# A change to a kernel

A Trainium2 kernel in raw Bass. Each change is traced through the code before it is run; then its result is given, and at the end why.

## The inputs

From the reference program:

~~~python
kernel_name = 'mk_xattn_ffn_d1_seqx_r4_b780c4'
~~~

The reference program's inputs, by name, type and shape:

~~~text
x: float32 [1, 2048, 256]
ctx_1024: float32 [1, 1601, 256]
L0_xattn_Wq: float32 [256, 256]
L0_xattn_bq: float32 [256]
L0_xattn_Wk: float32 [256, 256]
L0_xattn_bk: float32 [256]
L0_xattn_Wv: float32 [256, 256]
L0_xattn_bv: float32 [256]
L0_xattn_Wo: float32 [256, 256]
L0_xattn_bo: float32 [256]
L0_ffn_w1: float32 [1024, 256]
L0_ffn_b1: float32 [1024]
L0_ffn_w2: float32 [256, 1024]
L0_ffn_b2: float32 [256]
~~~

## The kernel

This version passes the check below. Parts that the changes do not touch are left out, as marked.

~~~python
from contextlib import ExitStack
import numpy as np
import concourse.bass as bass
from concourse import mybir
F32 = mybir.dt.float32
BF16 = mybir.dt.bfloat16
F32R = mybir.dt.float32r
ALU = mybir.AluOpType
ACT = mybir.ActivationFunctionType
AX = mybir.AxisListType
P = 128
D = 256
DC = D // P
T = 2048
S = 1601
F = 1024
FB = F // P
BANK = 512
TOPK = 32
ROUNDS = TOPK // 8
TILES = T // P
PAIRS = TILES // 2
SB = -(-S // P)
S_LAST = S - (SB - 1) * P
SC = -(-S // BANK)
S_EVEN = S + S % 2
WIDTH = S // SC - S // SC % 2
CHUNKS = [(c * WIDTH, WIDTH if c < SC - 1 else S - c * WIDTH) for c in range(SC)]
QUADS = [(g, min(g + 4, SB)) for g in range(0, SB, 4)]
NT = len(QUADS)
DV = D + 1
SCALE = float(D) ** -0.5
EPS = 1e-5
LOWEST = -3.4028234e38
MAGIC = 12582912.0
PIECE = 50
PIECES = S // PIECE
CAND = 8 * PIECES
FULL = 1 + TOPK
CTX_PIECE = 4
NCTX = -(-SB // 2)
TOPK_STEPS = 2 * ROUNDS - 1
DEPTH = (2, 4, 6, 8)
ROW1, ROW2, X2S = 7, 7, 5
LAST_ROUND = PAIRS + 2
WARM = 30
def build(nc, x, ctx, Wq, bq, Wk, bk, Wv, bv, Wo, bo, w1, b1, w2, b2, out):
    x_rows = x.rearrange("a t d -> (a t) d")
    out_rows = out.rearrange("a t d -> (a t) d")
    ctx_rows = ctx.rearrange("a s d -> (a s) d")
    with ExitStack() as stack:
        def sb(name, shape, dt=F32):
            return stack.enter_context(nc.sbuf_tensor(name, shape, dt))
        def sem(name):
            return stack.enter_context(nc.semaphore(name))
        score = [stack.enter_context(nc.psum_tensor(f"score{c}", [P, BANK], F32)) for c in range(SC)]
        banks = [stack.enter_context(nc.psum_tensor(f"bank{k}", [P, BANK], F32)) for k in range(4)]
        EARLY, TURN, RESULT = (0, 1, 2, 3), (0, 1), (2, 3)
        with ExitStack() as early:
            def early_sb(name, shape, dt=F32):
                return early.enter_context(nc.sbuf_tensor(name, shape, dt))
# ... lines 62 to 65 left out
        y2 = sb("y2", [P, 2, F])
# ... lines 67 to 69 left out
        cen = sb("cen", [P, 4, D])
        x2b = sb("x2b", [P, 4, D])
        x2 = sb("x2", [P, 4, D])
        y1 = sb("y1", [P, 2, D])
        y1T = sb("y1T", [P, DC, 2 * P], BF16)
# ... lines 75 to 91 left out
        wmean = sb("wmean", [P, 2])
        winv = sb("winv", [P, 2])
        minus_half = sb("minus_half", [P, 2])
        minus_one = sb("minus_one", [P, 2])
        magic_col = sb("magic_col", [P, 1])
        unmagic_col = sb("unmagic_col", [P, 1])
# ... lines 98 to 120 left out
        with nc.sbuf_tensor("ctx_sb", [P, SB, D], F32) as ctx_sb:
# ... lines 122 to 127 left out
        ln2_mv = sb("ln2_mv", [P, 4, 2])
        cen_max = sb("cen_max", [P, 4])
        row1 = sb("row1", [P, 2, ROW1, 2])
        g_ssq = sb("g_ssq", [P, 2])
        g_max = sb("g_max", [P, 2])
        row2 = sb("row2", [P, 2, ROW2, 2])
        wq_in, wk_in, wvo_in, bqk_in, bias_in = (sem(n) for n in ("wq_in", "wk_in", "wvo_in", "bqk_in", "bias_in"))
# ... lines 135 to 143 left out
        wq_step, wkq_high_ready = sem("wq_step"), sem("wkq_high_ready")
# ... lines 145 to 147 left out
        q_high_ready, q_low_ready = sem("q_high_ready"), sem("q_low_ready")
# ... lines 149 to 152 left out
        e_ready, masked, p_ready = sem("e_ready"), sem("masked"), sem("p_ready")
        x2_step = [sem("x2_step_0"), sem("x2_step_1")]
        xb_ready, bo_ready = sem("xb_ready"), sem("bo_ready")
        row1_step, y1_ready, x2b_ready = sem("row1_step"), sem("y1_ready"), sem("x2b_ready")
        g_ready, g_sq_ready, g_max_ready = sem("g_ready"), sem("g_sq_ready"), sem("g_max_ready")
        row2_step, y2_ready = sem("row2_step"), sem("y2_ready")
        place, uses, last = {}, [0] * 4, {EARLY: -1, TURN: -1, RESULT: -1}
        def fill(job, group):
            last[group] = (last[group] + 1) % len(group)
            k = group[last[group]]
            if uses[k]:
                nc.tensor.wait_ge(drained[k], uses[k])
            uses[k] += 1
            place[job] = k, uses[k]
            return banks[k]
        def full(ins, job):
            ins.then_inc(filled[place[job][0]], 1)
        def wait_full(engine, job):
            k, n = place[job]
            engine.wait_ge(filled[k], n)
            return banks[k]
        def drain(ins, job):
            ins.then_inc(drained[place[job][0]], 1)
        def wait_drained(engine, job):
            k, n = place[job]
            engine.wait_ge(drained[k], n)
        def live(j):
            return 0 <= j < PAIRS
        def later(j):
            return 0 < j < PAIRS
        def ctx_blocks(c):
            return -(-(CHUNKS[c][0] + CHUNKS[c][1]) // (2 * P))
        block = stack.enter_context(nc.Block())
        @block.tensor
        def _(pe):
# ... lines 188 to 192 left out
            def turn_blocks(job, group, blocks):
                bank = fill(job, group)
                for src, at in blocks:
                    rows = src.shape[0]
                    ins = pe.transpose(bank[0:src.shape[1], at:at + rows], src, ident[0:rows, 0:rows])
                full(ins, job)
# ... lines 199 to 205 left out
            def fold_queries():
                pe.wait_ge(wk_in, 16)
                pe.wait_ge(wq_step, 3 + DC)
                bank = fill("wkq", EARLY)
                for j in range(DC):
                    for o in range(DC):
                        ins = pe.matmul(bank[:, j * D:(j + 1) * D], W_rows["k"][:, o, j * P:(j + 1) * P],
                                        W_rows["q"][:, o, :], start=(o == 0), stop=(o == DC - 1))
                full(ins, "wkq")
            def fold_key_bias():
                bank = fill("k_bias", EARLY)
                pe.wait_ge(bqk_in, 2 * 16)
                for j in range(DC):
                    for o in range(DC):
                        ins = pe.matmul(bank[:, j:j + 1], W_rows["q"][:, o, j * P:(j + 1) * P], bk_col[:, o:o + 1],
                                        start=(o == 0), stop=(o == DC - 1))
                full(ins, "k_bias")
            def project_keys(c, o):
# ... lines 224 to 234 left out
            def turn_queries(j):
                pe.wait_ge(xn_ready, (j + 1) * 2)
                turn_blocks(("q", j), EARLY if j < 2 else TURN, [(xn[:, u, c * P:(c + 1) * P], c * D + u * P)
                                                                 for c in range(DC) for u in range(2)])
            def scores(t, c):
                at, n = CHUNKS[c]
                n += n % 2
                u, cols = t % 2, slice(at, at + n)
                qs = slice(u * P, (u + 1) * P)
                pe.wait_ge(q_low_ready, t // 2 + 1)
                if t == 0:
                    pe.wait_ge(edge_ready, 4)
                    wait_drained(pe, ("k", c, 0))
                    wait_drained(pe, ("k", c, 1))
                else:
                    pe.wait_ge(s_copied, (t - 1) * SC + c + 1)
                product_of_parts(
                    score[c][:, 0:n], [(q_high[:, k, qs], q_low[:, k, qs], k_high[:, k, cols], k_low[:, k, cols])
                                       for k in range(DC)]).then_inc(s_ready, 1)
# ... lines 254 to 257 left out
            def fold_values():
                wait_drained(pe, "wo")
                bank = fill("wvo", EARLY)
                for i in range(DC):
                    for c in range(DC):
                        ins = pe.matmul(bank[:, i * D:(i + 1) * D], W_rows["v"][:, c, i * P:(i + 1) * P], wo_T[:, c, :],
                                        start=(c == 0), stop=(c == DC - 1))
                full(ins, "wvo")
            def fold_value_bias():
                bank = fill("bvo", EARLY)
                pe.wait_ge(bv_spread, DC)
                for c in range(DC):
                    ins = pe.matmul(bank[:, 0:D], bv_bc[:, c, :], wo_T[:, c, :], start=(c == 0), stop=(c == DC - 1))
                full(ins, "bvo")
            def project_values(k):
                wait_drained(pe, "wvo")
# ... lines 274 to 285 left out
            def turn_w1(k):
                pe.wait_ge(ternary_ready, 1)
                turn_blocks(("w1", k), TURN, [(w1_sb[:, k % 2 * 4 + i, k // 2 * P:(k // 2 + 1) * P], i * P) for i in range(4)])
# ... lines 289 to 292 left out
            def turn_weights(t, q):
                pe.wait_ge(p_ready, t + 1)
                lo, hi = QUADS[q]
                turn_blocks(("p", t, q), TURN, [(e_all[:, t % 2, b * P:b * P + (P if b < SB - 1 else S_LAST)], (b - lo) * P)
                                                for b in range(lo, hi)])
            def weighted(t, q):
                wait_drained(pe, ("p", t, q))
                if q == 0:
                    fill(("x2", t), RESULT)
                bank = banks[place["x2", t][0]]
                lo, hi = QUADS[q]
                if t == 0 and q == 0:
                    for k in range(NCTX):
                        wait_drained(pe, ("vo", k))
                for b in range(lo, hi):
                    n = P if b < SB - 1 else S_LAST
                    ins = pe.matmul(bank[:, 0:DV], pT[0:n, t % 2, b * P:(b + 1) * P], vo[0:n, b, :],
                                    start=(b == 0), stop=(b == SB - 1))
                if q == NT - 1:
                    full(ins, ("x2", t))
            def turn_y1(j):
                pe.wait_ge(y1_ready, (j + 1) * 2)
                turn_blocks(("y1", j), TURN, [(y1[:, u, c * P:(c + 1) * P], c * D + u * P)
                                              for c in range(DC) for u in range(2)])
            def up(t, h):
                if h == 0:
                    wait_drained(pe, ("y1", t // 2))
                if t == 0 and h == 0:
                    for k in range(4):
                        wait_drained(pe, ("w1", k))
                bank = fill(("up", t, h), RESULT)
                u = t % 2
                for c in range(DC):
                    ins = pe.matmul(bank[:, :], y1T[:, c, u * P:(u + 1) * P], w1T[:, c, h * BANK:(h + 1) * BANK],
                                    start=(c == 0), stop=(c == DC - 1))
                full(ins, ("up", t, h))
            def turn_y2(t, h):
                pe.wait_ge(y2_ready, t + 1)
                turn_blocks(("y2", t, h), TURN, [(y2[:, t % 2, (h * 4 + k) * P:(h * 4 + k + 1) * P], k * P) for k in range(4)])
            def down(t):
                for h in range(2):
                    wait_drained(pe, ("y2", t, h))
                if t == 0:
                    for k in range(4):
                        wait_drained(pe, ("w2", k))
                bank = fill(("out", t), RESULT)
                u = t % 2
                for b in range(FB):
                    ins = pe.matmul(bank[:, 0:D], y2T[:, b, u * P:(u + 1) * P], w2T[:, b, :],
                                    start=(b == 0), stop=(b == FB - 1))
                full(ins, ("out", t))
# ... lines 344 to 373 left out
            scores(1, 1)
            project_values(5)
            project_values(6)
            scores(1, 2)
            scores(1, 3)
            turn_weights(0, 0)
            for r in range(LAST_ROUND):
                even, odd, up_even, up_odd = 2 * r, 2 * r + 1, 2 * r - 2, 2 * r - 1
                now, late, more = live(r), live(r - 1), live(r + 1)
                if more:
                    turn_queries(r + 1)
                if now:
                    turn_weights(even, 1)
# ... lines 387 to 449 left out
                    turn_y2(up_odd, 1)
                    down(up_even)
                if more:
                    turn_weights(even + 2, 0)
                if late:
                    down(up_odd)
        @block.sync
        def _(sp):
            def w_load(n, W, s):
                sp.dma_start(W_rows[n][:, :, :], W.rearrange("(c p) d -> p c d", p=P)).then_inc(s, 16)
            def load_x(j):
                for u in range(2):
                    if j:
                        sp.wait_ge(xn_ready, j * 2 + u - 1)
                    t = j * 2 + u
                    sp.dma_start(x_in[:, u, :], x_rows[t * P:(t + 1) * P, :]).then_inc(x_in_done, 16)
            def load_residual(t):
                if t >= 2:
                    sp.wait_ge(x2_step[t % 2], (t // 2 - 1) * X2S + 2)
                sp.dma_start(x_res[:, t % 2, :], x_rows[t * P:(t + 1) * P, :]).then_inc(x_res_in[t % 2], 16)
            def turn_counts(t):
                sp.wait_ge(counted, t + 1)
                sp.dma_start(counts_row[0:1, t % 2, :], counts[:, t % 2:t % 2 + 1],
                             allow_slow_non_contiguous=True).then_inc(counts_turned[t % 2], 16)
            def store(t):
                wait_drained(sp, ("out", t))
                sp.dma_start(out_rows[t * P:(t + 1) * P, :], o_sb[:, t % 4, :]).then_inc(stored[t % 4], 16)
            w_load("q", Wq, wq_in)
            w_load("k", Wk, wk_in)
            for k in range((SB - 1) // CTX_PIECE):
                lo, hi = k * CTX_PIECE, (k + 1) * CTX_PIECE
                sp.dma_start(ctx_sb[:, lo:hi, :],
                             ctx_rows[lo * P:hi * P, :].rearrange("(b p) d -> p b d", p=P)).then_inc(ctx_in[k], 16)
                if k == 0:
                    load_x(0)
            sp.dma_start(ctx_sb[0:S_LAST, SB - 1, :], ctx_rows[(SB - 1) * P:S, :]).then_inc(ctx_in[(SB - 1) // CTX_PIECE], 16)
            w_load("v", Wv, wvo_in)
            w_load("o", Wo, wvo_in)
            sp.dma_start(w1_sb[:, :, :], w1.rearrange("(b p) d -> p b d", p=P)).then_inc(wff_in, 16)
            sp.dma_start(w2_sb[:, :, :], w2.rearrange("(c p) f -> p c f", p=P)).then_inc(wff_in, 16)
            for t in range(2):
                load_residual(t)
            load_x(1)
            turn_counts(0)
            load_x(2)
            for r in range(LAST_ROUND):
                if live(r - 2):
                    store(2 * r - 4)
                    store(2 * r - 3)
                if live(r):
                    turn_counts(2 * r + 1)
                if live(r + 1):
                    load_residual(2 * r + 2)
                    turn_counts(2 * r + 2)
                    load_residual(2 * r + 3)
                if live(r + 3):
                    load_x(r + 3)
            for k in range(4):
                sp.wait_ge(stored[k], 16 * TILES // 4)
        @block.gpsimd
        def _(pool):
# ... lines 511 to 526 left out
            def normalise_scale(j):
                pool.wait_ge(ln1_step, (j + 1) * 4)
                pool.tensor_scalar(ln1_r[:, 0, :], ln1_mv[:, :, 1], EPS, None, ALU.add).then_inc(ln1_row, 1)
                pool.wait_ge(ln1_row, j * 2 + 1)
                pool.tensor_tensor(ln1_r[:, 1, :], ln1_r[:, 0, :], minus_half[:, :], ALU.pow).then_inc(ln1_row, 1)
            def normalise(j, u):
                pool.wait_ge(ln1_row, j * 2 + 2)
                if j:
                    pool.wait_ge(q_high_ready, j)
                pool.tensor_scalar(xn[:, u, :], x_in[:, u, :], ln1_mv[:, u, 0:1], ln1_r[:, 1, u:u + 1],
                                   ALU.subtract, ALU.mult).then_inc(xn_ready, 1)
            def split_queries(j):
                wait_drained(pool, ("q", j))
                pool.tensor_tensor(q_low[:, :, :], q_full[:, :, :], q_high[:, :, :],
                                   ALU.subtract).then_inc(q_low_ready, 1)
            def spread_value_bias():
                pool.wait_ge(bias_in, 4 * 16)
                for c in range(DC):
                    pool.tensor_scalar(bv_bc[:, c, :], ones[:, :], bv_col[:, c:c + 1], None, ALU.mult).then_inc(bv_spread, 1)
            def join_biases():
                wait_drained(pool, "bvo")
                pool.tensor_tensor(bo_bc[:, :], bo_bc[:, :], bvo_bc[:, :], ALU.add).then_inc(bo_ready, 1)
                pool.wait_ge(bo_ready, 1)
            def ternary(k, w):
                pool.wait_ge(wscale_step, 2)
                pool.tensor_scalar(w[:, :, :], w[:, :, :], winv[:, k:k + 1], MAGIC, ALU.mult,
                                   ALU.add).then_inc(ternary_step, 1)
                pool.wait_ge(ternary_step, k + 1)
                pool.tensor_scalar(w[:, :, :], w[:, :, :], MAGIC + 1.0, MAGIC - 1.0, ALU.min,
                                   ALU.max).then_inc(ternary_ready, 1)
            def residual(t):
                pool.wait_ge(x_res_in[t % 2], (t // 2 + 1) * 16)
                pool.tensor_tensor(x_res[:, t % 2, :], x_res[:, t % 2, :], bo_bc[:, :], ALU.add).then_inc(xb_ready, 1)
            def row_scales_1(j):
                v, base = j % 2, j * ROW1
                n = [0]
                def step(ins):
                    ins.then_inc(row1_step, 1)
                    n[0] += 1
                    pool.wait_ge(row1_step, base + n[0])
# ... lines 567 to 577 left out
                step(pool.tensor_tensor(sc, inverse, r, ALU.mult))
                pool.tensor_scalar(dq, step_size, wmean[:, 0:1], None, ALU.mult).then_inc(row1_step, 1)
            def quantise_1(j, u):
                t = 2 * j + u
                if j:
                    wait_full(pool, ("y1", j - 1))
                pool.tensor_scalar(y1[:, u, :], cen[:, t % 4, :], row1[:, j % 2, 5, u:u + 1], MAGIC,
                                   ALU.mult, ALU.add).then_inc(y1_ready, 1)
            def keep_residual(j, u):
                t = 2 * j + u
                pool.wait_ge(x2_step[u], j * X2S + 2)
                if j >= 2:
                    wait_drained(pool, ("out", t - 4))
                pool.tensor_tensor(x2b[:, t % 4, :], x2[:, t % 4, :], b2_bc[:, :], ALU.add).then_inc(x2b_ready, 1)
            def row_scales_2(j):
                v, base = j % 2, j * ROW2
                n = [0]
                def step(ins):
                    ins.then_inc(row2_step, 1)
                    n[0] += 1
                    pool.wait_ge(row2_step, base + n[0])
                pool.wait_ge(g_sq_ready, (j + 1) * 2)
                pool.wait_ge(g_max_ready, (j + 1) * 2)
                if j >= 2:
                    wait_drained(pool, ("out", 2 * j - 3))
                mean_sq, r, z, step_size, inverse, sc, dq = (row2[:, v, k, :] for k in range(7))
                step(pool.tensor_scalar(mean_sq, g_ssq[:, :], 1.0 / F, EPS, ALU.mult, ALU.add))
                step(pool.tensor_tensor(r, mean_sq, minus_half[:, :], ALU.pow))
                step(pool.tensor_tensor(z, r, g_max[:, :], ALU.mult))
                step(pool.tensor_scalar(step_size, z, 1e-5, 1.0 / 127.0, ALU.max, ALU.mult))
                step(pool.tensor_tensor(inverse, step_size, minus_one[:, :], ALU.pow))
                step(pool.tensor_tensor(sc, inverse, r, ALU.mult))
                pool.tensor_scalar(dq, step_size, wmean[:, 1:2], None, ALU.mult).then_inc(row2_step, 1)
            normalise_scale(0)
            for u in range(2):
                normalise(0, u)
            spread_value_bias()
            split_queries(0)
            normalise_scale(1)
            for u in range(2):
                normalise(1, u)
            join_biases()
            for r in range(LAST_ROUND):
                if live(r):
                    residual(2 * r)
                if live(r - 1):
                    row_scales_1(r - 1)
                    for u in range(2):
                        quantise_1(r - 1, u)
                if live(r):
                    residual(2 * r + 1)
                if live(r - 1):
                    keep_residual(r - 1, 0)
                if live(r + 1):
                    split_queries(r + 1)
                if r == 0:
                    ternary(0, w1_sb)
                if live(r + 2):
# ... lines 636 to 638 left out
                if live(r - 1):
                    keep_residual(r - 1, 1)
                if r == 0:
                    ternary(1, w2_sb)
                if live(r - 1):
                    row_scales_2(r - 1)
        @block.scalar
        def _(act):
            def take(job, dst, src, **how):
                wait_full(act, job)
                drain(act.activation(dst, src, ACT.Identity, **how), job)
            def bank(job):
                return banks[place[job][0]]
            def two_parts(job, width=D):
                return bank(job)[:, :].rearrange("p (c s) -> p c s", c=DC)[:, :, 0:width]
            def take_folded_queries():
                wait_full(act, "wkq")
                act.activation(wkq_high[:, :, :], two_parts("wkq"), ACT.Identity).then_inc(wkq_high_ready, 1)
            def take_key_bias():
                take("k_bias", k_bias[:, :], bank("k_bias")[:, 0:DC])
# ... lines 659 to 679 left out
            def copy_scores(t, c):
                at, n = CHUNKS[c]
                act.wait_ge(s_ready, t * SC + c + 1)
                if t >= 2:
                    act.wait_ge(p_ready, t - 1)
                act.activation(s_sb[:, t % 2, at:at + n], score[c][:, 0:n], ACT.Copy).then_inc(s_copied, 1)
            def take_wo():
                take("wo", wo_T[:, :, :], two_parts("wo"))
            def take_folded_values():
                wait_full(act, "wvo")
                act.activation(wvo_high[:, :, :], two_parts("wvo"), ACT.Identity).then_inc(wvo_high_ready, 1)
            def take_value_bias():
                take("bvo", bvo_bc[:, :], bank("bvo")[:, 0:D])
            def take_values(k):
                nb = min(2, SB - 2 * k)
                rows = P if 2 * k + nb < SB else S_LAST
                take(("vo", k), vo[0:rows, 2 * k:2 * k + nb, 0:D],
                     bank(("vo", k))[0:rows, 0:nb * D].rearrange("p (b d) -> p b d", b=nb))
            def sum_weights(k, w):
                act.wait_ge(wff_in, 32)
                if k:
                    act.wait_ge(wsum_ready, 1)
                act.activation(w1T[:, :, :].rearrange("p a b -> p (a b)"), w[:, :, :].rearrange("p a b -> p (a b)"), ACT.Abs,
                               accum_out=wsum[:, k:k + 1]).then_inc(wsum_ready, 1)
            def take_w1(k):
                b = k % 2 * 4
                take(("w1", k), w1T[:, k // 2, b * P:(b + 4) * P], bank(("w1", k))[:, :], bias=unmagic_col[:, 0:1])
# ... lines 707 to 710 left out
            def exp_all(t):
                act.wait_ge(max_ready, t + 1)
                if t >= 2:
                    wait_full(act, ("p", t - 2, NT - 1))
                act.activation(e_all[:, t % 2, :], s_sb[:, t % 2, :], ACT.Exp, bias=neg_max[:, t % 2:t % 2 + 1],
                               scale=SCALE).then_inc(e_ready, 1)
            def take_weights(t, q):
                lo, hi = QUADS[q]
                rows = P if hi < SB else S_LAST
                wait_full(act, ("p", t, q))
                drain(act.activation(pT[0:rows, t % 2, lo * P:hi * P], bank(("p", t, q))[0:rows, 0:(hi - lo) * P], ACT.Copy),
                      ("p", t, q))
            def take_y1(j):
                if j:
                    wait_full(act, ("up", 2 * j - 1, 1))
                take(("y1", j), y1T[:, :, :], two_parts(("y1", j)), bias=unmagic_col[:, 0:1])
            def gelu(t):
                for h in range(2):
                    wait_drained(act, ("up", t, h))
                act.activation(g[:, t % 2, :], g[:, t % 2, :], ACT.Gelu).then_inc(g_ready, 1)
            def squares(t):
                act.wait_ge(g_ready, t + 1)
                if t:
                    act.wait_ge(g_sq_ready, t)
                if t >= 2:
                    act.wait_ge(row2_step, (t // 2) * ROW2)
                act.activation(g_sq[:, :], g[:, t % 2, :], ACT.Square,
                               accum_out=g_ssq[:, t % 2:t % 2 + 1]).then_inc(g_sq_ready, 1)
            def quantise_2(t):
                j = t // 2
                act.wait_ge(row2_step, j * ROW2 + 6)
                if t >= 2:
                    wait_full(act, ("y2", t - 2, 1))
                act.activation(y2[:, t % 2, :], g[:, t % 2, :], ACT.Identity, scale=row2[:, j % 2, 5, t % 2:t % 2 + 1],
                               bias=magic_col[:, 0:1]).then_inc(y2_ready, 1)
            def take_y2(t, h):
                if t >= 2:
                    wait_full(act, ("out", t - 2))
                u = t % 2
                take(("y2", t, h), y2T[:, h * 4:h * 4 + 4, u * P:(u + 1) * P],
                     bank(("y2", t, h))[:, :].rearrange("p (b n) -> p b n", b=4), bias=unmagic_col[:, 0:1])
            for column, b in ((bq_col, bq), (bk_col, bk)):
                act.dma_start(column[:, :], b.rearrange("(c p) -> p c", p=P),
                              allow_slow_non_contiguous=True).then_inc(bqk_in, 16)
            act.wait_ge(const_ready, 6)
            take_folded_queries()
# ... lines 757 to 781 left out
            take_values(4)
            copy_scores(1, 1)
            take_values(5)
            take_values(6)
            copy_scores(1, 2)
            sum_weights(0, w1_sb)
            for r in range(LAST_ROUND + 1):
                even, odd, up_even, up_odd = 2 * r, 2 * r + 1, 2 * r - 2, 2 * r - 1
                now, late, more = live(r), live(r - 1), live(r + 1)
                if live(r - 2):
                    take_y2(up_odd - 2, 1)
                if now:
                    copy_scores(odd, 3)
# ... lines 795 to 844 left out
                    take_y2(up_even, 1)
                if more:
                    copy_scores(odd + 2, 1)
                    copy_scores(odd + 2, 2)
                if late:
                    take_y2(up_odd, 0)
        @block.vector
        def _(dve):
            def ln1_stats(j):
                dve.wait_ge(x_in_done, (j + 1) * 32)
                for u in range(2):
                    dve.bn_stats(ln1_part[:, u, :], x_in[:, u, :]).then_inc(ln1_step, 1)
                for u in range(2):
                    dve.wait_ge(ln1_step, j * 4 + u + 1)
                    dve.bn_aggr(ln1_mv[:, u, :], ln1_part[:, u, :]).then_inc(ln1_step, 1)
            def spread_query_bias():
                dve.wait_ge(wq_in, 16)
                dve.tensor_reduce(wq_sum[:, :], W_rows["q"][:, :, :], AX.X, ALU.add).then_inc(wq_step, 1)
                dve.wait_ge(bqk_in, 2 * 16)
                dve.wait_ge(wq_step, 1)
                dve.tensor_tensor(wq_shift[:, :], bq_col[:, :], wq_sum[:, :], ALU.subtract).then_inc(wq_step, 1)
# ... lines 866 to 871 left out
            def two_parts(job, width=D):
                return banks[place[job][0]][:, :].rearrange("p (c o) -> p c o", c=DC)[:, :, 0:width]
            def leave_folded_queries():
                dve.wait_ge(wkq_high_ready, 1)
                drain(dve.tensor_tensor(wkq_low[:, :, :], two_parts("wkq"), wkq_high[:, :, :], ALU.subtract), "wkq")
# ... lines 877 to 882 left out
            def leave_keys(c, o):
                at, n = CHUNKS[c]
                dve.wait_ge(k_high_ready, c * DC + o + 1)
                drain(dve.scalar_tensor_tensor(k_low[:, o, at:at + n], banks[place["k", c, o][0]][:, 0:n], k_bias[:, o:o + 1],
                                               k_high[:, o, at:at + n], ALU.add, ALU.subtract), ("k", c, o))
            def leave_folded_values():
                dve.wait_ge(wvo_high_ready, 1)
                drain(dve.tensor_tensor(wvo_low[:, :, :], two_parts("wvo"), wvo_high[:, :, :], ALU.subtract), "wvo")
            def weight_means():
                src = wait_full(dve, "mean")
                drain(dve.tensor_scalar(wmean[:, :], src[:, 0:2], 1.0 / (D * F), 1e-5, ALU.mult, ALU.max), "mean")
                wait_drained(dve, "mean")
                dve.reciprocal(winv[:, :], wmean[:, :]).then_inc(wscale_step, 2)
            def candidates(t, c):
                dve.wait_ge(s_copied, t * SC + c + 1)
                for k in range(c * PIECES // SC, (c + 1) * PIECES // SC):
                    end = (k + 1) * PIECE if k < PIECES - 1 else S
                    ins = dve.max(cand[:, t % 2, k:CAND:PIECES], s_sb[:, t % 2, k * PIECE:end])
                ins.then_inc(cand_ready, 1)
            def best_8(t, k):
                u, base = t % 2, t // 2 * TOPK_STEPS
                if k == 0:
                    dve.wait_ge(cand_ready, (t + 1) * SC)
                else:
                    dve.wait_ge(topk_step[u], base + 2 * k)
                dve.max(best[:, u, k, :], cand[:, u, 0:DEPTH[k] * PIECES]).then_inc(topk_step[u], 1)
                if k == 0:
                    dve.wait_ge(topk_step[u], base + 1)
                    dve.tensor_scalar(neg_max[:, u:u + 1], best[:, u, 0, 0:1], -SCALE, None,
                                      ALU.mult).then_inc(max_ready, 1)
# ... lines 913 to 917 left out
            def next_8(t, k):
                drop_8(t, k - 1)
                best_8(t, k)
            def least_kept(t):
                return best[:, t % 2, ROUNDS - 1, 7:8]
            def weigh(t):
                u = t % 2
                dve.wait_ge(topk_step[u], (t // 2 + 1) * TOPK_STEPS)
                dve.wait_ge(e_ready, t + 1)
                dve.scalar_tensor_tensor(e_all[:, u, :], s_sb[:, u, :], least_kept(t), e_all[:, u, :],
                                         ALU.is_ge, ALU.mult).then_inc(masked, 1)
            def count(t):
                u = t % 2
                dve.wait_ge(topk_step[u], (t // 2 + 1) * TOPK_STEPS)
                dve.scalar_tensor_tensor(cand_ge[:, :], cand[:, u, :], least_kept(t), cand_worth[:, :],
                                         ALU.is_ge, ALU.mult, accum_out=counts[:, u:u + 1]).then_inc(counted, 1)
            def largest_count(t):
                u = t % 2
                dve.wait_ge(counts_turned[u], (t // 2 + 1) * 16)
                dve.tensor_reduce(doubtful[:, u:u + 1], counts_row[0:1, u, :], AX.X, ALU.max).then_inc(settled, 1)
            def release(t):
                u = t % 2
                dve.wait_ge(settled, t + 1)
                largest = dve.value_load(doubtful[0:1, u:u + 1], min_val=0, max_val=2 * FULL * CAND)
                with dve.If(largest > TOPK // ROUNDS):
                    dve.sem_clear(general_step)
                    for k in range(ROUNDS):
                        src = s_left[:, :] if k else s_sb[:, u, :]
                        if k:
                            dve.wait_ge(general_step, 2 * k)
                        dve.max(best_of_all[:, :], src).then_inc(general_step, 1)
                        dve.wait_ge(general_step, 2 * k + 1)
                        dve.match_replace(s_left[:, :], best_of_all[:, :], src, LOWEST).then_inc(general_step, 1)
                    dve.wait_ge(general_step, 2 * ROUNDS)
                    dve.wait_ge(masked, t + 1)
                    dve.scalar_tensor_tensor(e_all[:, u, :], s_left[:, :], LOWEST, e_all[:, u, :], ALU.is_equal,
                                             ALU.mult).then_inc(general_step, 1)
                    dve.wait_ge(general_step, 2 * ROUNDS + 1)
                with dve.Else():
                    pass
                dve.wait_ge(masked, t + 1)
                dve.sem_inc(p_ready, 1)
            def attended(t):
                u, v, base = t % 2, t % 4, t // 2 * X2S
                src = wait_full(dve, ("x2", t))
                dve.wait_ge(xb_ready, t + 1)
                if t >= 4:
                    dve.wait_ge(x2b_ready, t - 3)
                    dve.wait_ge(y1_ready, t - 3)
                dve.reciprocal(inv_sum[:, u:u + 1], src[:, D:DV]).then_inc(x2_step[u], 1)
                dve.wait_ge(x2_step[u], base + 1)
                drain(dve.scalar_tensor_tensor(x2[:, v, :], src[:, 0:D], inv_sum[:, u:u + 1], x_res[:, u, :],
                                               ALU.mult, ALU.add), ("x2", t))
            def moments(t):
                u, v, base = t % 2, t % 4, t // 2 * X2S
                wait_drained(dve, ("x2", t))
                dve.bn_stats(ln2_part[:, u, :], x2[:, v, :]).then_inc(x2_step[u], 1)
                dve.wait_ge(x2_step[u], base + 2)
                dve.bn_aggr(ln2_mv[:, v, :], ln2_part[:, u, :]).then_inc(x2_step[u], 1)
            def centre(t):
                u, v, base = t % 2, t % 4, t // 2 * X2S
                dve.wait_ge(x2_step[u], base + 3)
                dve.tensor_scalar(cen[:, v, :], x2[:, v, :], ln2_mv[:, v, 0:1], None, ALU.subtract).then_inc(x2_step[u], 1)
                dve.wait_ge(x2_step[u], base + 4)
                dve.tensor_reduce(cen_max[:, v:v + 1], cen[:, v, :], AX.X, ALU.max,
                                  apply_absolute_value=True).then_inc(x2_step[u], 1)
            def hidden(t, h):
                j, u = t // 2, t % 2
                dve.wait_ge(row1_step, (j + 1) * ROW1)
                if t >= 2:
                    dve.wait_ge(y2_ready, t - 1)
                src = wait_full(dve, ("up", t, h))
                drain(dve.scalar_tensor_tensor(g[:, u, h * BANK:(h + 1) * BANK], src[:, :], row1[:, j % 2, 6, u:u + 1],
                                               b1_bc[:, h * BANK:(h + 1) * BANK], ALU.mult, ALU.add), ("up", t, h))
            def gelu_max(t):
                u = t % 2
                dve.wait_ge(g_ready, t + 1)
                if t >= 2:
                    dve.wait_ge(row2_step, t // 2 * ROW2)
                dve.tensor_reduce(g_max[:, u:u + 1], g[:, u, :], AX.X, ALU.max,
                                  apply_absolute_value=True).then_inc(g_max_ready, 1)
            def output(t):
                j, u = t // 2, t % 2
                dve.wait_ge(x2b_ready, t + 1)
                dve.wait_ge(row2_step, (j + 1) * ROW2)
                if t >= 4:
                    dve.wait_ge(stored[t % 4], 16 * (t // 4))
                src = wait_full(dve, ("out", t))
                drain(dve.scalar_tensor_tensor(o_sb[:, t % 4, :], src[:, 0:D], row2[:, j % 2, 6, u:u + 1],
                                               x2b[:, t % 4, :], ALU.mult, ALU.add), ("out", t))
            dve.memset(cand_worth[:, :], 1.0).then_inc(worth_ready, 1)
# ... lines 1009 to 1024 left out
            leave_folded_values()
            leave_context(6)
            leave_keys(2, 1)
            ln1_stats(1)
            leave_keys(3, 0)
            leave_keys(3, 1)
            for r in range(-1, LAST_ROUND):
                even, odd, up_even, up_odd = 2 * r, 2 * r + 1, 2 * r - 2, 2 * r - 1
                now, late, more = live(r), live(r - 1), live(r + 1)
                if live(r - 2):
                    output(up_even - 2)
                if now:
                    candidates(odd, 2)
# ... lines 1038 to 1097 left out
                if more:
                    release(even + 2)
                if now:
                    centre(odd)
                if more:
                    candidates(odd + 2, 1)
_INS = ["x", "ctx_1024", "L0_xattn_Wq", "L0_xattn_bq", "L0_xattn_Wk", "L0_xattn_bk", "L0_xattn_Wv", "L0_xattn_bv",
        "L0_xattn_Wo", "L0_xattn_bo", "L0_ffn_w1", "L0_ffn_b1", "L0_ffn_w2", "L0_ffn_b2"]
def kernel(**inputs):
    from concourse import bacc
    from concourse.bass_utils import run_bass_kernel_spmd
    nc = bacc.Bacc("TRN2", target_bir_lowering=False, num_devices=1)
    arrays, args = {}, []
    for name in _INS:
        a = np.ascontiguousarray(inputs[name])
        arrays[f"in_{name}"] = a
        args.append(nc.dram_tensor(f"in_{name}", a.shape, mybir.dt.from_np(a.dtype), kind="ExternalInput").ap())
    args.append(nc.dram_tensor("out", (1, T, D), F32, kind="ExternalOutput").ap())
    build(nc, *args)
    r = run_bass_kernel_spmd(nc, [arrays], core_ids=[0])
    return r.results[0]["out"]
~~~

## The check

Each version is built for the chip and then run in the instruction-level simulator with its race detector on. The run must end, and the outputs must be finite and agree with the reference within bounds. A version can fail by a data race, a semaphore race, a deadlock, NaN or inf, wrong values, a read of memory that it has not written, or a refusal by the build. The simulator fills memory that was never written with NaN and refuses most reads of bytes that still belong to an earlier tile.

## Change 1, to the kernel above

~~~diff
--- before.py
+++ after.py
@@ -43,6 +43,7 @@
 DEPTH = (2, 4, 6, 8)
 ROW1, ROW2, X2S = 7, 7, 5
 LAST_ROUND = PAIRS + 2
+LAST = TILES - 2
 WARM = 30
 def build(nc, x, ctx, Wq, bq, Wk, bk, Wv, bv, Wo, bo, w1, b1, w2, b2, out):
     x_rows = x.rearrange("a t d -> (a t) d")
@@ -156,10 +157,11 @@
         row1_step, y1_ready, x2b_ready = sem("row1_step"), sem("y1_ready"), sem("x2b_ready")
         g_ready, g_sq_ready, g_max_ready = sem("g_ready"), sem("g_sq_ready"), sem("g_max_ready")
         row2_step, y2_ready = sem("row2_step"), sem("y2_ready")
-        place, uses, last = {}, [0] * 4, {EARLY: -1, TURN: -1, RESULT: -1}
+        last1_step, last2_step = ([sem(f"{n}_{u}") for u in range(2)] for n in ("last1_step", "last2_step"))
+        place, uses, latest = {}, [0] * 4, [k - 4 for k in range(4)]
         def fill(job, group):
-            last[group] = (last[group] + 1) % len(group)
-            k = group[last[group]]
+            k = min(group, key=lambda b: latest[b])
+            latest[k] = len(place)
             if uses[k]:
                 nc.tensor.wait_ge(drained[k], uses[k])
             uses[k] += 1
@@ -213,8 +215,9 @@
                                         W_rows["q"][:, o, :], start=(o == 0), stop=(o == DC - 1))
                 full(ins, "wkq")
             def fold_key_bias():
+                pe.wait_ge(wq_step, 3 + DC)
+                pe.wait_ge(bqk_in, 2 * 16)
                 bank = fill("k_bias", EARLY)
-                pe.wait_ge(bqk_in, 2 * 16)
                 for j in range(DC):
                     for o in range(DC):
                         ins = pe.matmul(bank[:, j:j + 1], W_rows["q"][:, o, j * P:(j + 1) * P], bk_col[:, o:o + 1],
@@ -264,6 +267,7 @@
                                         start=(c == 0), stop=(c == DC - 1))
                 full(ins, "wvo")
             def fold_value_bias():
+                wait_drained(pe, "wo")
                 bank = fill("bvo", EARLY)
                 pe.wait_ge(bv_spread, DC)
                 for c in range(DC):
@@ -314,10 +318,13 @@
                 pe.wait_ge(y1_ready, (j + 1) * 2)
                 turn_blocks(("y1", j), TURN, [(y1[:, u, c * P:(c + 1) * P], c * D + u * P)
                                               for c in range(DC) for u in range(2)])
+            def turn_y1_tile(t):
+                u = t % 2
+                pe.wait_ge(y1_ready, t + 1)
+                turn_blocks(("y1", t), TURN, [(y1[:, u, c * P:(c + 1) * P], c * D + u * P) for c in range(DC)])
             def up(t, h):
-                if h == 0:
-                    wait_drained(pe, ("y1", t // 2))
-                if t == 0 and h == 0:
+                wait_drained(pe, ("y1", t // 2 if t < LAST else t))
+                if t == 0:
                     for k in range(4):
                         wait_drained(pe, ("w1", k))
                 bank = fill(("up", t, h), RESULT)
@@ -377,7 +384,7 @@
             scores(1, 2)
             scores(1, 3)
             turn_weights(0, 0)
-            for r in range(LAST_ROUND):
+            for r in range(PAIRS - 1):
                 even, odd, up_even, up_odd = 2 * r, 2 * r + 1, 2 * r - 2, 2 * r - 1
                 now, late, more = live(r), live(r - 1), live(r + 1)
                 if more:
@@ -453,6 +460,41 @@
                     turn_weights(even + 2, 0)
                 if late:
                     down(up_odd)
+            for q in range(1, NT):
+                turn_weights(LAST, q)
+            for q in range(2):
+                weighted(LAST, q)
+            turn_y1(PAIRS - 2)
+            weighted(LAST, 2)
+            up(LAST - 2, 0)
+            weighted(LAST, 3)
+            up(LAST - 2, 1)
+            for h in range(2):
+                up(LAST - 1, h)
+            turn_weights(LAST + 1, 0)
+            turn_y1_tile(LAST)
+            turn_weights(LAST + 1, 1)
+            weighted(LAST + 1, 0)
+            for h in range(2):
+                up(LAST, h)
+            turn_weights(LAST + 1, 2)
+            weighted(LAST + 1, 1)
+            turn_weights(LAST + 1, 3)
+            weighted(LAST + 1, 2)
+            weighted(LAST + 1, 3)
+            for t in range(LAST - 2, LAST):
+                for h in range(2):
+                    turn_y2(t, h)
+                down(t)
+            turn_y1_tile(LAST + 1)
+            for h in range(2):
+                turn_y2(LAST, h)
+            for h in range(2):
+                up(LAST + 1, h)
+            down(LAST)
+            for h in range(2):
+                turn_y2(LAST + 1, h)
+            down(LAST + 1)
         @block.sync
         def _(sp):
             def w_load(n, W, s):
@@ -465,7 +507,7 @@
                     sp.dma_start(x_in[:, u, :], x_rows[t * P:(t + 1) * P, :]).then_inc(x_in_done, 16)
             def load_residual(t):
                 if t >= 2:
-                    sp.wait_ge(x2_step[t % 2], (t // 2 - 1) * X2S + 2)
+                    wait_drained(sp, ("x2", t - 2))
                 sp.dma_start(x_res[:, t % 2, :], x_rows[t * P:(t + 1) * P, :]).then_inc(x_res_in[t % 2], 16)
             def turn_counts(t):
                 sp.wait_ge(counted, t + 1)
@@ -532,7 +574,7 @@
             def normalise(j, u):
                 pool.wait_ge(ln1_row, j * 2 + 2)
                 if j:
-                    pool.wait_ge(q_high_ready, j)
+                    wait_full(pool, ("q", j - 1))
                 pool.tensor_scalar(xn[:, u, :], x_in[:, u, :], ln1_mv[:, u, 0:1], ln1_r[:, 1, u:u + 1],
                                    ALU.subtract, ALU.mult).then_inc(xn_ready, 1)
             def split_queries(j):
@@ -585,10 +627,20 @@
                                    ALU.mult, ALU.add).then_inc(y1_ready, 1)
             def keep_residual(j, u):
                 t = 2 * j + u
-                pool.wait_ge(x2_step[u], j * X2S + 2)
+                wait_drained(pool, ("x2", t))
                 if j >= 2:
                     wait_drained(pool, ("out", t - 4))
                 pool.tensor_tensor(x2b[:, t % 4, :], x2[:, t % 4, :], b2_bc[:, :], ALU.add).then_inc(x2b_ready, 1)
+            def root_1(t):
+                u = t % 2
+                pool.wait_ge(last1_step[u], 1)
+                pool.tensor_tensor(row1[:, t // 2 % 2, 1, u:u + 1], row1[:, t // 2 % 2, 0, u:u + 1], minus_half[:, 0:1],
+                                   ALU.pow).then_inc(last1_step[u], 1)
+            def root_2(t):
+                u = t % 2
+                pool.wait_ge(last2_step[u], 1)
+                pool.tensor_tensor(row2[:, t // 2 % 2, 1, u:u + 1], row2[:, t // 2 % 2, 0, u:u + 1], minus_half[:, 0:1],
+                                   ALU.pow).then_inc(last2_step[u], 1)
             def row_scales_2(j):
                 v, base = j % 2, j * ROW2
                 n = [0]
@@ -617,7 +669,7 @@
             for u in range(2):
                 normalise(1, u)
             join_biases()
-            for r in range(LAST_ROUND):
+            for r in range(PAIRS):
                 if live(r):
                     residual(2 * r)
                 if live(r - 1):
@@ -626,6 +678,8 @@
                         quantise_1(r - 1, u)
                 if live(r):
                     residual(2 * r + 1)
+                if r == PAIRS - 1:
+                    root_1(LAST)
                 if live(r - 1):
                     keep_residual(r - 1, 0)
                 if live(r + 1):
@@ -642,6 +696,11 @@
                     ternary(1, w2_sb)
                 if live(r - 1):
                     row_scales_2(r - 1)
+            keep_residual(PAIRS - 1, 0)
+            root_1(LAST + 1)
+            keep_residual(PAIRS - 1, 1)
+            root_2(LAST)
+            root_2(LAST + 1)
         @block.scalar
         def _(act):
             def take(job, dst, src, **how):
@@ -724,6 +783,12 @@
                 if j:
                     wait_full(act, ("up", 2 * j - 1, 1))
                 take(("y1", j), y1T[:, :, :], two_parts(("y1", j)), bias=unmagic_col[:, 0:1])
+            def take_y1_tile(t):
+                u = t % 2
+                for h in range(2):
+                    wait_full(act, ("up", LAST - 1, h))
+                take(("y1", t), y1T[:, :, u * P:(u + 1) * P], two_parts(("y1", t))[:, :, u * P:(u + 1) * P],
+                     bias=unmagic_col[:, 0:1])
             def gelu(t):
                 for h in range(2):
                     wait_drained(act, ("up", t, h))
@@ -738,9 +803,13 @@
                                accum_out=g_ssq[:, t % 2:t % 2 + 1]).then_inc(g_sq_ready, 1)
             def quantise_2(t):
                 j = t // 2
-                act.wait_ge(row2_step, j * ROW2 + 6)
+                if t < LAST:
+                    act.wait_ge(row2_step, j * ROW2 + 6)
+                else:
+                    act.wait_ge(last2_step[t % 2], 6)
                 if t >= 2:
-                    wait_full(act, ("y2", t - 2, 1))
+                    for h in range(2):
+                        wait_full(act, ("y2", t - 2, h))
                 act.activation(y2[:, t % 2, :], g[:, t % 2, :], ACT.Identity, scale=row2[:, j % 2, 5, t % 2:t % 2 + 1],
                                bias=magic_col[:, 0:1]).then_inc(y2_ready, 1)
             def take_y2(t, h):
@@ -785,7 +854,7 @@
             take_values(6)
             copy_scores(1, 2)
             sum_weights(0, w1_sb)
-            for r in range(LAST_ROUND + 1):
+            for r in range(PAIRS - 1):
                 even, odd, up_even, up_odd = 2 * r, 2 * r + 1, 2 * r - 2, 2 * r - 1
                 now, late, more = live(r), live(r - 1), live(r + 1)
                 if live(r - 2):
@@ -848,6 +917,38 @@
                     copy_scores(odd + 2, 2)
                 if late:
                     take_y2(up_odd, 0)
+            take_y2(LAST - 3, 1)
+            copy_scores(LAST + 1, 3)
+            for q in range(NT):
+                take_weights(LAST, q)
+            exp_all(LAST + 1)
+            take_y1(PAIRS - 2)
+            gelu(LAST - 2)
+            squares(LAST - 2)
+            take_weights(LAST + 1, 0)
+            take_y1_tile(LAST)
+            gelu(LAST - 1)
+            take_weights(LAST + 1, 1)
+            squares(LAST - 1)
+            take_weights(LAST + 1, 2)
+            take_weights(LAST + 1, 3)
+            quantise_2(LAST - 2)
+            quantise_2(LAST - 1)
+            for h in range(2):
+                take_y2(LAST - 2, h)
+            gelu(LAST)
+            for h in range(2):
+                take_y2(LAST - 1, h)
+            squares(LAST)
+            quantise_2(LAST)
+            take_y1_tile(LAST + 1)
+            for h in range(2):
+                take_y2(LAST, h)
+            gelu(LAST + 1)
+            squares(LAST + 1)
+            quantise_2(LAST + 1)
+            for h in range(2):
+                take_y2(LAST + 1, h)
         @block.vector
         def _(dve):
             def ln1_stats(j):
@@ -981,9 +1082,52 @@
                 dve.wait_ge(x2_step[u], base + 4)
                 dve.tensor_reduce(cen_max[:, v:v + 1], cen[:, v, :], AX.X, ALU.max,
                                   apply_absolute_value=True).then_inc(x2_step[u], 1)
+            def tile_scales(row, v, u, done, largest, mean):
+                n = [2]
+                def step(ins):
+                    ins.then_inc(done, 1)
+                    n[0] += 1
+                    dve.wait_ge(done, n[0])
+                dve.wait_ge(done, 2)
+                r, z, step_size, inverse, sc, dq = (row[:, v, k, u:u + 1] for k in range(1, 7))
+                step(dve.tensor_tensor(z, r, largest, ALU.mult))
+                step(dve.tensor_scalar(step_size, z, 1e-5, 1.0 / 127.0, ALU.max, ALU.mult))
+                step(dve.reciprocal(inverse, step_size))
+                step(dve.tensor_tensor(sc, inverse, r, ALU.mult))
+                dve.tensor_scalar(dq, step_size, mean, None, ALU.mult).then_inc(done, 1)
+            def tile_spread_1(t):
+                u, v = t % 2, t % 4
+                dve.wait_ge(x2_step[u], (t // 2 + 1) * X2S)
+                dve.wait_ge(y1_ready, LAST - 2)
+                dve.tensor_scalar(row1[:, t // 2 % 2, 0, u:u + 1], ln2_mv[:, v, 1:2], 1.0 + EPS, EPS * EPS, ALU.mult,
+                                  ALU.add).then_inc(last1_step[u], 1)
+            def tile_scales_1(t):
+                u, v = t % 2, t % 4
+                tile_scales(row1, t // 2 % 2, u, last1_step[u], cen_max[:, v:v + 1], wmean[:, 0:1])
+            def quantise_1(t):
+                u = t % 2
+                dve.wait_ge(last1_step[u], 6)
+                wait_full(dve, ("y1", t // 2 - 1))
+                if t == LAST + 1:
+                    dve.wait_ge(y1_ready, LAST + 1)
+                dve.tensor_scalar(y1[:, u, :], cen[:, t % 4, :], row1[:, t // 2 % 2, 5, u:u + 1], MAGIC,
+                                  ALU.mult, ALU.add).then_inc(y1_ready, 1)
+            def tile_spread_2(t):
+                u = t % 2
+                dve.wait_ge(g_sq_ready, t + 1)
+                dve.wait_ge(y2_ready, LAST - 2)
+                dve.tensor_scalar(row2[:, t // 2 % 2, 0, u:u + 1], g_ssq[:, u:u + 1], 1.0 / F, EPS, ALU.mult,
+                                  ALU.add).then_inc(last2_step[u], 1)
+            def tile_scales_2(t):
+                u = t % 2
+                dve.wait_ge(g_max_ready, t + 1)
+                tile_scales(row2, t // 2 % 2, u, last2_step[u], g_max[:, u:u + 1], wmean[:, 1:2])
             def hidden(t, h):
                 j, u = t // 2, t % 2
-                dve.wait_ge(row1_step, (j + 1) * ROW1)
+                if t < LAST:
+                    dve.wait_ge(row1_step, (j + 1) * ROW1)
+                else:
+                    dve.wait_ge(last1_step[u], ROW1)
                 if t >= 2:
                     dve.wait_ge(y2_ready, t - 1)
                 src = wait_full(dve, ("up", t, h))
@@ -999,7 +1143,10 @@
             def output(t):
                 j, u = t // 2, t % 2
                 dve.wait_ge(x2b_ready, t + 1)
-                dve.wait_ge(row2_step, (j + 1) * ROW2)
+                if t < LAST:
+                    dve.wait_ge(row2_step, (j + 1) * ROW2)
+                else:
+                    dve.wait_ge(last2_step[u], ROW2)
                 if t >= 4:
                     dve.wait_ge(stored[t % 4], 16 * (t // 4))
                 src = wait_full(dve, ("out", t))
@@ -1028,7 +1175,7 @@
             ln1_stats(1)
             leave_keys(3, 0)
             leave_keys(3, 1)
-            for r in range(-1, LAST_ROUND):
+            for r in range(-1, PAIRS - 1):
                 even, odd, up_even, up_odd = 2 * r, 2 * r + 1, 2 * r - 2, 2 * r - 1
                 now, late, more = live(r), live(r - 1), live(r + 1)
                 if live(r - 2):
@@ -1101,6 +1248,50 @@
                     centre(odd)
                 if more:
                     candidates(odd + 2, 1)
+            output(LAST - 4)
+            candidates(LAST + 1, 2)
+            candidates(LAST + 1, 3)
+            best_8(LAST + 1, 0)
+            output(LAST - 3)
+            next_8(LAST + 1, 1)
+            next_8(LAST + 1, 2)
+            next_8(LAST + 1, 3)
+            count(LAST + 1)
+            weigh(LAST + 1)
+            attended(LAST)
+            hidden(LAST - 2, 0)
+            largest_count(LAST + 1)
+            hidden(LAST - 2, 1)
+            release(LAST + 1)
+            moments(LAST)
+            hidden(LAST - 1, 0)
+            centre(LAST)
+            hidden(LAST - 1, 1)
+            tile_spread_1(LAST)
+            gelu_max(LAST - 2)
+            tile_scales_1(LAST)
+            quantise_1(LAST)
+            gelu_max(LAST - 1)
+            hidden(LAST, 0)
+            hidden(LAST, 1)
+            attended(LAST + 1)
+            moments(LAST + 1)
+            centre(LAST + 1)
+            tile_spread_1(LAST + 1)
+            gelu_max(LAST)
+            tile_scales_1(LAST + 1)
+            quantise_1(LAST + 1)
+            output(LAST - 2)
+            tile_spread_2(LAST)
+            output(LAST - 1)
+            tile_scales_2(LAST)
+            hidden(LAST + 1, 0)
+            hidden(LAST + 1, 1)
+            output(LAST)
+            gelu_max(LAST + 1)
+            tile_spread_2(LAST + 1)
+            tile_scales_2(LAST + 1)
+            output(LAST + 1)
 _INS = ["x", "ctx_1024", "L0_xattn_Wq", "L0_xattn_bq", "L0_xattn_Wk", "L0_xattn_bk", "L0_xattn_Wv", "L0_xattn_bv",
         "L0_xattn_Wo", "L0_xattn_bo", "L0_ffn_w1", "L0_ffn_b1", "L0_ffn_w2", "L0_ffn_b2"]
 def kernel(**inputs):
~~~

### Trace

1. Hunks in order.
- `LAST = TILES - 2` is 14, with PAIRS = 8.
- New semaphores `last1_step`, `last2_step`, two each. `fill` now picks the least recently filled bank of a group through `latest`, for PSUM banks 0 to 3.
- `fold_key_bias` and `fold_value_bias` gain waits (`wq_step`, `"wo"`).
- `turn_y1_tile(t)` is new; `up` waits on `("y1", ...)` for both halves.
- The PE, Pool, ACT and DVE loops are shortened and hand-written tails follow.
- SP `load_residual` and Pool `keep_residual` wait on the drain of `("x2", ...)`; `normalise` waits on `("q", j-1)` full.
- Pool `root_1`, `root_2`; ACT `take_y1_tile` and new waits in `quantise_2`; DVE `tile_scales`, `tile_spread_*`, `quantise_1`, and new waits in `hidden` and `output`. They touch `row1`, `row2`, `y1`, `y1T`, `last*_step`.

2. Bank choice. Initial `latest` is [-4,-3,-2,-1], and `latest[k] = len(place)` grows with each new job. Keys ("y1", 14) and ("y1", 15) do not collide with ("y1", 0..6). EARLY alone gives banks 0,1,2,3 in rotation. Within TURN (0,1) or RESULT (2,3) alone, the least recently filled of two banks is always the one not filled last, so each two-bank group alternates. `place` is filled while the tensor block is written, which precedes SP, Pool, ACT and DVE, so the moved waits find their keys. The early jobs in left-out lines cannot be followed bank by bank.

3. Moved waits. Is `x_res` released safely? `attended(t)` reads `x_res[:, u, :]` in the very instruction that drains ("x2", t), so `wait_drained(sp, ("x2", t - 2))` covers the last reader. For `keep_residual`, that instruction also writes `x2[:, v, :]`, so the drain is its completion. For `normalise`, the readers of `xn` are the transposes whose last one fills ("q", j-1); the Trainium skill's tensor engine page says matmuls complete in program order, a transpose being a matmul. These close.

4. Step counts of the last pair. `tile_spread_1` takes `last1_step[u]` to 1, `root_1` waits 1 and makes 2, `tile_scales` starts with `dve.wait_ge(done, 2)` and its four steps reach 6, and `dq` makes 7. `quantise_1` waits 6 and `hidden` waits ROW1 = 7. Indices: `range(1, 7)` puts sc at 5 and dq at 6, which are the columns read. The same holds for `last2_step`: `quantise_2` waits 6, `output` waits 7.

5. Is `row1[:, 1]` free when `tile_spread_1(14)` writes it? Pair 7 shares v = 1 with pair 5. `y1_ready >= LAST - 2` = 12 means tiles 0 to 11 are quantised, and `hidden(10..11)` stand earlier on DVE than `centre(14)`, whose last `x2_step` increment `tile_spread_1(14)` waits for. `y1_ready` reaches 14 from Pool (pairs 0 to 6), then 15 and 16 from DVE; `wait_full(dve, ("y1", t // 2 - 1))` is ("y1", 6), whose transposes waited for 14, so the increments are ordered. All [P,1] operands lie in SBUF, legal for DVE.

6. Partial use of a bank in `turn_y1_tile`. It writes columns c*256 + u*128, 128 wide, and `take_y1_tile` reads `two_parts(...)[:, :, u * P:(u + 1) * P]`, the same columns. The half of `y1T` it overwrites was read by `up(12 + u, ·)`; both `up(13, h)` are awaited full. No stale read here.

7. Now the RESULT banks in the PE tail, since `weighted` keeps its bank open across four calls. It fills at `if q == 0: fill(("x2", t), RESULT)` and signals only at `if q == NT - 1: full(...)`, with NT = 4 (SB = 13). `down(10)` and `down(11)` end the loop; call their banks A and B. Then:
- `weighted(14, 0)`: x2_14 in A.
- `weighted(14, 1)`, `turn_y1(6)` (TURN), `weighted(14, 2)`: no RESULT fill.
- `up(12, 0)`: B, waiting for out 11 drained by `output(11)`.
- `weighted(14, 3)`: x2_14 full.
- `up(12, 1)`: A, waiting for x2_14 drained by `attended(14)`, which can run.
- `up(13, 0)`: B after `hidden(12, 0)`. `up(13, 1)`: A after `hidden(12, 1)`.

8. Next lines: `turn_weights(LAST + 1, 0)`, `turn_y1_tile(LAST)`, `turn_weights(LAST + 1, 1)` use TURN only. Then `weighted(LAST + 1, 0)` fills x2_15 in B, after `hidden(13, 0)`. Then `for h in range(2): up(LAST, h)`: `up(14, 0)` takes A after `hidden(13, 1)`. `up(14, 1)` must choose between A (just filled) and B (x2_15); `min(..., key=latest)` gives B. `uses[B]` already counts x2_15, so PE meets `nc.tensor.wait_ge(drained[k], uses[k])` for the drain of x2_15.

9. Who drains x2_15? Only `attended(15)`, which begins with `wait_full(dve, ("x2", 15))`. That full comes from `weighted(15, 3)`. On PE, `weighted(LAST + 1, 1)`, `(…, 2)` and `(…, 3)` all stand after `up(LAST, 1)`, in one instruction stream. PE therefore waits for a drain that depends on its own later matmuls. Could a different bank parity escape it? The fills from `weighted(15, 0)` are three successive RESULT fills in a group of two, so the third always lands on the first's bank, whatever A and B are. DVE agrees: `hidden(LAST, 1)` stands before `attended(LAST + 1)`, and it waits for the up(14, 1) fill that never happens.

10. Does anything fail before? `weighted(14, ·)` shows the contrast: only one `up` sits between its calls 0 and 3, so its bank is not asked for again while open. Pool `root_1(14)` waits for `tile_spread_1(14)`, which needs `centre(14)` and y1_ready 12, both reachable; `attended(14)` needs x2b_ready 11, given by pair 5. `attended(15)` is the first thing out of reach. ACT `gelu(14)` then waits for the up(14, 1) drain, Pool waits at `keep_residual(7, 1)` for x2_15, and SP never stores the last tiles.

11. Weighing. The scale formulas, counts and slot reuse of the last pair close on printed lines. The early bank rotation is partly unseen and carries no verdict. The cycle of steps 8 and 9 rests on printed lines alone and holds on every schedule: PE blocks at `up(14, 1)` on the bank that `weighted(15, 0)` opened. The forecast is a deadlock.

Verdict before the run: it deadlocks (chance of passing: 3 in 100).

### Result

The version deadlocked.

~~~text
DeadlockException: Deadlock detected!
simulate(): machine quiescent with 12 timeline(s) still parked — deadlock:
  Core 0: DVE waits for ACT, ACT waits for PE, PE waits for DVE.
  The program has branches, so an instruction said to be still to come may never run.
  Core 0: DVE is stuck at I-5551 (EventSemaphore, just before kernel.py:1134): y2_ready (Sem169) is 12 and must be >= 13. ACT I-3423 (Activation, kernel.py:813) would add 1, but comes 3 instructions after I-3417, where ACT is stuck; 3 more instructions would add to it.
  Core 0: ACT is stuck at I-3417 (Activation, kernel.py:780): filled_0 (Sem121) is 62 and must be >= 63. PE I-1996 (Matmult, kernel.py:199) would add 1, but comes 6 instructions after I-1989, where PE is stuck; 5 more instructions would add to it.
  Core 0: PE is stuck at I-1989 (Matmult, kernel.py:333): drained_3 (Sem128) is 34 and must be >= 35. DVE I-5556 (TensorScalarPtr, kernel.py:1134) would add 1, but comes 3 instructions after I-5551, where DVE is stuck; 4 more instructions would add to
~~~

## Trying a fix

Steps 8 and 9 found it: PE's `drained_3` 35 is the wait in `up(14, 1)`. ACT's `filled_0` 63 is `take_weights(15, 2)`. DVE stops one call earlier than step 9 says: `hidden(14, 0)` needs `y2_ready` 13 from `quantise_2(12)`, so turns 2 and 3 must precede `weighted(15, 0)`.

~~~diff
--- before.py
+++ after.py
@@ -475,10 +475,10 @@
             turn_y1_tile(LAST)
             turn_weights(LAST + 1, 1)
-            weighted(LAST + 1, 0)
             for h in range(2):
                 up(LAST, h)
             turn_weights(LAST + 1, 2)
+            turn_weights(LAST + 1, 3)
+            weighted(LAST + 1, 0)
             weighted(LAST + 1, 1)
-            turn_weights(LAST + 1, 3)
             weighted(LAST + 1, 2)
             weighted(LAST + 1, 3)
~~~

Both `up(14, h)` now take banks released by `hidden(13, h)`. ACT can take all weight turns and reach `quantise_2(12)`, so `hidden(14, 0)` frees the bank for `weighted(15, 0)`. `hidden(14, 1)` and `attended(15)` then free the banks for `down(12)` and `down(13)`. Later waits close in program order, and `place` counts follow the new order. A race hidden by the stop, or in the tail never run, remains the main risk. Chance of passing: 85 in 100.

The patched version passed the check.

The pass confirms the patched order in the simulator; it was not run on a chip. It cures the fault: no `up` now comes between the `weighted(LAST + 1, q)` calls. "must precede" is too wide: turns 2 and 3 must precede `weighted(15, 0)` only where `up(14, 0)` and `up(14, 1)` do too. It gives up interleaving those turns with `weighted(15, 0)` and `weighted(15, 1)`. The printed tail shows no second such place.

## Why change 1 failed

The deciding rule is in `fill`: a bank is refilled only after its drain, so a two-bank group cannot take two further fills while one job is still open. Before the change, `up_even = 2 * r - 2` likely kept the last pair's `up` calls a round behind its `weighted` calls.

A chip would hang too, since these waits are in the program; the Trainium skill's hang page lists unsatisfiable waits as a cause.

The trace in hindsight. The forecast was right. Step 8, with step 9's PE self-cycle, decided it.

Step 9 is false in "it waits for the up(14, 1) fill that never happens": DVE does not reach `hidden(14, 1)`.

Step 10 is false in "`attended(15)` is the first thing out of reach": `hidden(14, 0)` is, by DVE order. "ACT `gelu(14)` then waits" is false: ACT stops earlier. "Pool waits at `keep_residual(7, 1)`" is false: `root_1(15)` precedes it and lacks `tile_spread_1(15)`.

Step 5's place of `hidden(10..11)` on DVE rests on left-out loop lines. The early bank rotation of step 2 is no obstacle: the failing run got past it, and the patched version passed.

To carry over. When a tail is reordered by hand around a small group of rotating PSUM banks, count the fills between a job's first and last matmul: as many fills as the group has banks ask for the open bank again. Check the draining engine's order as well.
